# A change to a kernel

A Trainium2 kernel in raw Bass. Each change is traced through the code before it is run; then its result is given, and at the end why.

## The inputs

From the reference program:

~~~python
kernel_name = 'mk_xattn_seq_d4_seqx_r4_9c9aa0'
~~~

The reference program's inputs, by name, type and shape:

~~~text
x: float32 [8, 100, 512]
ctx_2048: float32 [8, 361, 512]
mask_BxS2_ik0: int32 [8, 361]
mask_Bx1xSxS2_ff0: float32 [8, 1, 100, 361]
L0_xattn_q_w: float32 [512, 512]
L0_xattn_q_b: float32 [512]
L0_xattn_kv_w: float32 [512, 1024]
L0_xattn_kv_b: float32 [1024]
L0_xattn_out_w: float32 [512, 512]
L0_xattn_out_b: float32 [512]
L0_xattn_postnorm_w: float32 [512]
L0_xattn_mlp_w1: float32 [512, 2048]
L0_xattn_mlp_b1: float32 [2048]
L0_xattn_mlp_w2: float32 [2048, 512]
L0_xattn_mlp_b2: float32 [512]
L1_xattn_ln1_w: float32 [512]
L1_xattn_ln1_b: float32 [512]
L1_xattn_ln2_w: float32 [512]
L1_xattn_ln2_b: float32 [512]
L1_xattn_maa_x: float32 [512]
L1_xattn_maa_w: float32 [512]
L1_xattn_maa_k: float32 [512]
L1_xattn_maa_v: float32 [512]
L1_xattn_maa_r: float32 [512]
L1_xattn_maa_g: float32 [512]
L1_xattn_maa_w1: float32 [512, 160]
L1_xattn_maa_w2: float32 [5, 32, 512]
L1_xattn_time_decay: float32 [512]
L1_xattn_decay_w1: float32 [512, 64]
L1_xattn_decay_w2: float32 [64, 512]
L1_xattn_faaaa: float32 [32, 16, 1]
L1_xattn_Wr: float32 [512, 512]
L1_xattn_Wk: float32 [512, 512]
L1_xattn_Wv: float32 [512, 512]
L1_xattn_Wg: float32 [512, 512]
L1_xattn_Wo: float32 [512, 512]
L1_xattn_gn_w: float32 [512]
L1_xattn_gn_b: float32 [512]
L1_xattn_fmaa_k: float32 [512]
L1_xattn_fmaa_r: float32 [512]
L1_xattn_fWk: float32 [512, 512]
L1_xattn_fWr: float32 [512, 512]
L1_xattn_fWv: float32 [512, 512]
L2_xattn_ln1_scale: float32 [512]
L2_xattn_ln1_offset: float32 [512]
L2_xattn_wq1: float32 [512, 2048]
L2_xattn_bq1: float32 [2048]
L2_xattn_wk1: float32 [512, 2048]
L2_xattn_bk1: float32 [2048]
L2_xattn_wv1: float32 [512, 2048]
L2_xattn_bv1: float32 [2048]
L2_xattn_wo1: float32 [2048, 512]
L2_xattn_bo1: float32 [512]
L2_xattn_bias_k1: float32 [1, 1, 16, 128]
L2_xattn_bias_v1: float32 [1, 1, 16, 128]
L2_xattn_ln2_scale: float32 [512]
L2_xattn_ln2_offset: float32 [512]
L2_xattn_wq2: float32 [512, 2048]
L2_xattn_bq2: float32 [2048]
L2_xattn_wk2: float32 [512, 2048]
L2_xattn_bk2: float32 [2048]
L2_xattn_wv2: float32 [512, 2048]
L2_xattn_bv2: float32 [2048]
L2_xattn_wo2: float32 [2048, 512]
L2_xattn_bo2: float32 [512]
L2_xattn_bias_k2: float32 [1, 1, 16, 128]
L2_xattn_bias_v2: float32 [1, 1, 16, 128]
L2_xattn_ln_mlp_scale: float32 [512]
L2_xattn_ln_mlp_offset: float32 [512]
L2_xattn_w_fc1: float32 [512, 2048]
L2_xattn_b_fc1: float32 [2048]
L2_xattn_w_fc2: float32 [2048, 512]
L2_xattn_b_fc2: float32 [512]
L3_xattn_Wq: float32 [512, 512]
L3_xattn_bq: float32 [512]
L3_xattn_Wk: float32 [512, 128]
L3_xattn_bk: float32 [128]
L3_xattn_Wv: float32 [512, 128]
L3_xattn_bv: float32 [128]
L3_xattn_Wo: float32 [512, 512]
L3_xattn_bo: float32 [512]
L3_xattn_gamma: float32 [512]
L3_xattn_beta: float32 [512]
~~~

## The kernel

This version passes the check below. Parts that the changes do not touch are left out, as marked.

~~~python
from contextlib import ExitStack
import concourse.bass as bass
from concourse import mybir
F32 = mybir.dt.float32
F32R = mybir.dt.float32r
I32 = mybir.dt.int32
ALU = mybir.AluOpType
ACT = mybir.ActivationFunctionType
AX = mybir.AxisListType
P = 128
B, L, D = 8, 100, 512
S = 361
KT = D // P
HALF = 4 * L
# ... lines 15 to 20 left out
F_MLP = 2048
FT = F_MLP // P
# ... lines 23 to 30 left out
def product(pe, out, a, b, cut_a, cut_b, start, stop):
    pe.matmul(out, cut_a(a.hi), cut_b(b.hi), start=start, stop=False)
    pe.matmul(out, cut_a(a.hi), cut_b(b.lo), start=False, stop=False)
    return pe.matmul(out, cut_a(a.lo), cut_b(b.hi), start=False, stop=stop)
def at(batch, events, event, back=0):
    return events * (batch + 2 - back) + event + 1
class Semaphores:
    def __init__(self, nc):
        self.nc, self.taken, self.ended = nc, [], []
    def take(self, name):
        self.taken.append(self.nc.alloc_semaphore(name))
        return self.taken[-1]
# ... lines 43 to 70 left out
def column(k, name, j=0, n=1, rows=slice(0, P)):
    tile, first, _ = PARAM_AT[name]
    return k.params[rows, tile, first + j:first + j + n]
def setup(nc, k, ins, ctx):
    k.ident = ctx.enter_context(nc.sbuf_tensor("ident", [P, P], F32))
# ... lines 76 to 79 left out
    k.X = ctx.enter_context(nc.sbuf_tensor("X", [L, B, D], F32))
    k.states = ctx.enter_context(nc.sbuf_tensor("states", [P, KT, 2, B], F32))
    with ExitStack() as own:
        own.callback(k.sems.end_phase)
        rows = own.enter_context(nc.sbuf_tensor("param_rows", [P, len(PARAM_TILES), P], F32))
# ... lines 85 to 87 left out
        zeroed = k.sems.take("rows_zeroed")
        blank = k.sems.take("ident_blank")
        ready = k.sems.take("ident_ready")
        loaded = k.sems.take("params_loaded")
        k.x_loaded = k.sems.take("x_loaded")
        turned = k.sems.take("params_turned")
        copied = k.sems.take("params_copied")
# ... lines 95 to 104 left out
        def _(pool):
# ... lines 106 to 108 left out
            pool.memset(k.ident[:], 0.0).then_inc(blank, 1)
# ... lines 110 to 113 left out
        def _(sp):
            sp.dma_start(k.X[:], ins["x"].rearrange("b l d -> l b d")).then_inc(k.x_loaded, 16)
# ... lines 116 to 145 left out
def layer0_attention(nc, k, ins, ctx):
    x, context, mask = ins["x"], ins["ctx_2048"], ins["mask_BxS2_ik0"]
    k.ctxT = {part: nc.dram_tensor(f"ctxT_{part}", [B, P, KT, S], F32R, kind="Internal").ap() for part in ("hi", "lo")}
    def sem(name):
        return k.sems.take(name)
    with ExitStack() as own:
        own.callback(k.sems.end_phase)
        def sb(name, shape, dt=F32):
            return own.enter_context(nc.sbuf_tensor(name, shape, dt))
# ... lines 155 to 160 left out
        hT = [Split(own, nc, f"hT{s}", [P, KT, N0]) for s in range(2)]
# ... lines 162 to 171 left out
        sums = [sb(f"sums{s}", [L, H0]) for s in range(2)]
# ... lines 173 to 257 left out
        def _(pe):
# ... lines 259 to 261 left out
            with pe.Fori(0, B // 2) as i:
                for s in range(2):
# ... lines 264 to 304 left out
                    def turn(h):
                        pe.wait_ge(exped, at(b, H0, h))
                        pe.wait_ge(probsT_copied, at(b, H0, h - 2))
                        for j in range(NT0):
                            mm = pe.transpose(ps_probsT[h % 2][0:T0, j * L:(j + 1) * L],
                                              probs[h % 4][:, j * T0:(j + 1) * T0], k.ident[0:L, 0:L])
                        mm.then_inc(turned, 1)
# ... lines 312 to 328 left out
        def _(act):
# ... lines 330 to 338 left out
            with act.Fori(0, B // 2) as i:
                for s in range(2):
                    b = 2 * i + s
                    act.wait_ge(ctxT_stored[s], 32 * (i + 1))
                    for t in range(KT):
                        act.wait_ge(tile_done, at(b, TILES, t))
                        act.activation(own_T[s][:, t, :], work[bank_of(t)][:, S:S + L], ACT.Copy)
                        hT[s].round(act, lambda x: x[:, t, :], work[bank_of(t)][:, 0:N0]).then_inc(rounded, 1)
                    for m in range(KT):
                        tile = KT + 1 + m
                        act.wait_ge(tile_done, at(b, TILES, tile))
                        act.activation(keysT[:, m, :], work[bank_of(tile)][:, 0:N0], ACT.Identity,
                                       scale=1.0 / DH0, bias=keys_bias[:, m:m + 1]).then_inc(act_copied, 1)
                    def copy_probsT(h):
                        act.wait_ge(turned, at(b, H0, h))
                        act.wait_ge(attended, at(b, H0, h - 2))
                        act.activation(probsT[h % 2][:].rearrange("p j l -> p (j l)"),
                                       ps_probsT[h % 2][0:T0, 0:NT0 * L], ACT.Copy).then_inc(probsT_copied, 1)
                    for h in range(H0):
                        act.wait_ge(maxed, at(b, H0, h))
                        act.activation(probs[h % 4][:], probs[h % 4][:], ACT.Exp, bias=neg_max[:, h:h + 1],
                                       accum_out=sums[s][:, h:h + 1]).then_inc(exped, 1)
# ... lines 361 to 364 left out
        def _(dve):
# ... lines 366 to 377 left out
            dve.tensor_scalar(keys_bias[:], column(k, "kv_b_keys", 0, KT), 1.0 / DH0, None, ALU.mult)
# ... lines 379 to 382 left out
            with dve.Fori(0, B // 2) as i:
                for s in range(2):
                    b = 2 * i + s
                    for t in range(KT):
                        dve.wait_ge(rounded, at(b, KT, t))
                        hT[s].rest(dve, lambda x: x[:, t, :], work[bank_of(t)][:, 0:N0]).then_inc(dve_copied, 1)
                    dve.wait_ge(tile_done, at(b, TILES, KT))
                    for j in range(4):
                        r = slice(DH0 * j, DH0 * (j + 1))
                        last = dve.tensor_tensor(
                            q_heads[r, j:H0:4, :], work[bank_of(KT)][r, 0:HALF].rearrange("p (m l) -> p m l", m=KT),
                            column(k, "L0_xattn_q_b", 0, KT, rows=r).unsqueeze(2).broadcast_to([DH0, KT, L]), ALU.add)
                    last.then_inc(dve_copied, 1)
                    for j in range(NT0):
                        tile = 2 * KT + 1 + j
                        dve.wait_ge(tile_done, at(b, TILES, tile))
                        dve.tensor_tensor(values[:, j, :], work[bank_of(tile)][0:T0, :], v_bias[0:T0, 1:2 * D:2],
                                          ALU.add).then_inc(dve_copied, 1)
# ... lines 401 to 404 left out
                    for h in range(H0):
                        dve.wait_ge(scored, at(b, H0, h))
                        dve.wait_ge(turned, at(b, H0, h - 4))
                        dve.tensor_tensor(probs[h % 4][:], ps_scores[h % 2][0:L, 0:N0], mask_add[s][:], ALU.add
                                          ).then_inc(shifted, 1)
                        dve.wait_ge(shifted, at(b, H0, h))
                        dve.tensor_reduce(neg_max[:, h:h + 1], probs[h % 4][:], AX.X, ALU.max, negate=True
                                          ).then_inc(maxed, 1)
                    dve.wait_ge(exped, at(b, H0, H0 - 1))
                    dve.reciprocal(rsum[:], sums[s][:]).then_inc(inverted, 1)
# ... lines 415 to 419 left out
class Tiles:
    def __init__(self, k, name, banks, stages):
        self.filled = k.sems.take(f"{name}_filled")
        self.emptied = {"a": k.sems.take(f"{name}_act_emptied"),
                        "d": k.sems.take(f"{name}_dve_emptied")}
        self.banks = banks
# ... lines 426 to 433 left out
    def bank(self, stage, j):
        return self.banks[(self.first[stage] + j) % len(self.banks)]
    def wait_free(self, pe, stage, j):
        before = self.first[stage] + j - len(self.banks)
# ... lines 438 to 440 left out
    def wait_filled(self, eng, stage, j):
        eng.wait_ge(self.filled, self.first[stage] + j + 1)
    def wait_out(self, eng, stage, tiles=None):
        last = {}
        for j in (range(self.size[stage]) if tiles is None else tiles):
            e, n = self.by[self.first[stage] + j]
            last[e] = max(last.get(e, 0), n)
# ... lines 448 to 451 left out
def psum_banks(nc, ctx, name, n):
    return [ctx.enter_context(nc.psum_tensor(f"{name}{i}", [P, 512], F32)) for i in range(n)]
def half_tokens(t, tile, half):
    return t[:, tile, half * HALF:(half + 1) * HALF]
def turn_tokens(pe, k, tiles, stage, src, ready):
    for half in range(HALVES):
        for t in range(KT):
            j = half * KT + t
            tiles.wait_free(pe, stage, j)
            for c in range(4):
# ... lines 462 to 464 left out
                mm = pe.transpose(tiles.bank(stage, j)[:, c * L:(c + 1) * L],
                                  src[:, b, t * P:(t + 1) * P], k.ident[0:L, 0:L])
            mm.then_inc(tiles.filled, 1)
def project_tokens(pe, tiles, stage, lhs, weights, n_k, ready=None):
    for b in range(B):
        tiles.wait_free(pe, stage, b)
        if ready is not None:
# ... lines 472 to 475 left out
        mm.then_inc(tiles.filled, 1)
def round_tiles(act, tiles, stage, split, whole, rounded):
    for j in range(2 * KT):
        half, t = divmod(j, KT)
        tiles.wait_out(act, stage, [j])
        split.round(act, lambda x: half_tokens(x, t, half), half_tokens(whole, t, half)).then_inc(rounded, 1)
def split_tiles(dve, split, whole, rounded):
    for j in range(2 * KT):
        half, t = divmod(j, KT)
        dve.wait_ge(rounded, j + 1)
        split.rest(dve, lambda x: half_tokens(x, t, half), half_tokens(whole, t, half))
# ... lines 487 to 490 left out
def norm_half_dve(dve, k, src, dst, stats, eps, half, n):
# ... lines 492 to 503 left out
    dve.tensor_scalar(stats.shifted[:, r], stats.mean_var[:, r, 1], eps, None, ALU.add).then_inc(sem["shifted"], 1)
# ... lines 505 to 514 left out
def norm_stats(nc, ctx, name):
    def sb(what, shape):
        return ctx.enter_context(nc.sbuf_tensor(f"{name}_{what}", shape, F32))
# ... lines 518 to 523 left out
def norm_features(nc, k, ctx, name, dst, scale, offset, eps, split=None, state=None, add_row=None):
    def tile_of(t, half):
        if state is None:
            return by_batch(half_tokens(dst, t, half))
        return prev_tokens(dst, t, half, 1)
    with ExitStack() as own:
# ... lines 530 to 532 left out
        tiles = Tiles(k, name, psum_banks(nc, own, f"{name}_ps", 8), [("T", 2 * KT, "ad")])
        n0 = k.norms
        k.norms += HALVES
        loaded = k.sems.take(f"{name}_loaded")
        row = own.enter_context(nc.sbuf_tensor(f"{name}_row", [L, D], F32)) if add_row is not None else None
        rounded = k.sems.take(f"{name}_rounded")
        block = own.enter_context(nc.Block())
        @block.sync
        def _(sp):
            if row is not None:
                sp.dma_start(row[:], add_row.partition_broadcast(L)).then_inc(loaded, 16)
        @block.gpsimd
        def _(pool):
            k.sems.clear_ended(pool)
            for half in range(HALVES):
                invert_half_pool(pool, k, stats, half, n0 + half)
            if state is not None:
                pool.tensor_copy(dst[:, :, :, 0], k.states[:, :, state, :])
            if row is not None:
                pool.wait_ge(loaded, 16)
                for b in range(B):
                    pool.wait_ge(k.stat_sem["normed"], 4 * n0 + b + 1)
                    pool.tensor_tensor(k.X[:, b, :], k.X[:, b, :], row[:], ALU.add)
        @block.tensor
        def _(pe):
            turn_tokens(pe, k, tiles, "T", N, lambda b: pe.wait_ge(k.stat_sem["normed"], 4 * n0 + b + 1))
        @block.scalar
        def _(act):
            for j in tiles.mine("a", "T"):
                half, t = divmod(j, KT)
                tiles.wait_filled(act, "T", j)
                act.activation(tile_of(t, half), by_batch(tiles.bank("T", j)[:, 0:HALF]), ACT.Identity,
                               bias=column(k, offset, t), scale=column(k, scale, t)).then_inc(tiles.emptied["a"], 1)
            if split is not None:
                round_tiles(act, tiles, "T", split, dst, rounded)
        @block.vector
        def _(dve):
            for half in range(HALVES):
                norm_half_dve(dve, k, k.X, N, stats, eps, half, n0 + half)
            for j in tiles.mine("d", "T"):
                half, t = divmod(j, KT)
                tiles.wait_filled(dve, "T", j)
                dve.tensor_scalar(tile_of(t, half), by_batch(tiles.bank("T", j)[:, 0:HALF]), column(k, scale, t),
                                  column(k, offset, t), ALU.mult, ALU.add).then_inc(tiles.emptied["d"], 1)
            if split is not None:
                split_tiles(dve, split, dst, rounded)
def load_features(sp, dst, src, sem):
    sp.dma_start(dst[:], src.rearrange("(k p) n -> p k n", p=P)).then_inc(sem, 16)
def mlp(nc, k, ctx, name, hT, w1, w2, bias1, func):
# ... lines 582 to 588 stand in the diff
    with ExitStack() as own:
        own.callback(k.sems.end_phase)
        up_w = Split(own, nc, f"{name}_up", [P, KT, F_MLP])
        down_w = Split(own, nc, f"{name}_down", [P, FT, D])
# ... lines 593 to 600 stand in the diff
        filled = k.sems.take(f"{name}_filled")
        activated = k.sems.take(f"{name}_activated")
# ... lines 603 to 610 stand in the diff
                return up_w, lambda x: x[:, :, cols], lambda x: x[:].rearrange("p (k n) -> p k n", k=KT)
            return down_w, lambda x: x[:, c * CHUNK:(c + 1) * CHUNK, :], lambda x: x[:].rearrange("p (f n) -> p f n", n=D)
        @block.sync
        def _(sp):
            up = w1.rearrange("(k p) n -> p k n", p=P)
            down = w2.rearrange("(f p) n -> p f n", p=P)
            for n, (kind, c) in enumerate(pieces):
                if n >= STAGES:
                    sp.wait_ge(w_split, n - STAGES + 1)
                _, cut, view = piece_of(kind, c)
                sp.dma_start(view(staged[n % STAGES]), cut(up if kind == "up" else down)
                             ).then_inc(loaded[n % STAGES], 16)
        @block.gpsimd
        def _(pool):
# ... lines 625 to 660 stand in the diff
                n = pieces.index((kind, c))
# ... lines 662 to 667 stand in the diff
                if half == 0:
                    if c + 1 < CHUNKS:
                        round_piece("up", c + 1)
                    round_piece("down", c)
                for f in range(CHUNK):
                    n = step * CHUNK + f
# ... lines 674 to 685 stand in the diff
                n = pieces.index((kind, c))
# ... lines 687 to 692 stand in the diff
                if half == 0:
                    if c + 1 < CHUNKS:
                        split_piece("up", c + 1)
                    split_piece("down", c)
                for f in range(CHUNK):
# ... lines 698 to 708 stand in the diff
        def sb(name, shape):
            return own.enter_context(nc.sbuf_tensor(name, shape, F32))
        out_w = sb("out_w", [P, KT, D])
        out_b = sb("out_b", [L, D])
        mlp_b2 = sb("mlp_b2", [L, D])
        attT = sb("attT", [P, KT, B * L])
        Y = sb("Y", [L, B, D])
        hT = sb("l0_whole", [P, KT, B * L])
        square = sb("square", [L, D])
        sum_squares = sb("sum_squares", [L, B])
        mean_square = sb("mean_square", [L, B])
        inverse = sb("inverse", [L, B])
        tiles = Tiles(k, "l0o", psum_banks(nc, own, "l0o_ps", 8),
                      [("attT", 2 * KT, "ad"), ("out", B, "d"), ("hT", 2 * KT, "ad")])
        loaded = k.sems.take("l0o_loaded")
        residual = k.sems.take("l0o_residual")
        squared = k.sems.take("l0o_squared")
        meaned = k.sems.take("l0o_meaned")
        inverted = k.sems.take("l0o_inverted")
        normed = k.sems.take("l0o_normed")
        rounded = k.sems.take("l0o_rounded")
        block = own.enter_context(nc.Block())
        @block.sync
        def _(sp):
            load_features(sp, out_w, ins["L0_xattn_out_w"], loaded)
            sp.dma_start(out_b[:], ins["L0_xattn_out_b"].partition_broadcast(L)).then_inc(loaded, 16)
            sp.dma_start(mlp_b2[:], ins["L0_xattn_mlp_b2"].partition_broadcast(L)).then_inc(loaded, 16)
        @block.tensor
        def _(pe):
            turn_tokens(pe, k, tiles, "attT", k.ATT, lambda b: None)
            pe.wait_ge(loaded, 48)
            project_tokens(pe, tiles, "out", attT, out_w, KT,
                           lambda b: tiles.wait_out(pe, "attT", range((b // 4) * KT, (b // 4 + 1) * KT)))
            turn_tokens(pe, k, tiles, "hT", Y, lambda b: pe.wait_ge(normed, b + 1))
        @block.gpsimd
        def _(pool):
            k.sems.clear_ended(pool)
            pool.wait_ge(loaded, 48)
            for b in range(B):
                pool.tensor_tensor(Y[:, b, :], k.X[:, b, :], out_b[:], ALU.add).then_inc(residual, 1)
            for half in range(HALVES):
                r = slice(4 * half, 4 * half + 4)
# ... lines 751 to 753 left out
            for b in range(B):
                pool.wait_ge(residual, b + 1)
                pool.tensor_tensor(k.X[:, b, :], k.X[:, b, :], mlp_b2[:], ALU.add)
        @block.scalar
        def _(act):
            for j in tiles.mine("a", "attT"):
                tiles.wait_filled(act, "attT", j)
                act.activation(half_tokens(attT, j % KT, j // KT), tiles.bank("attT", j)[:, 0:HALF], ACT.Copy
# ... lines 762 to 768 left out
            for j in tiles.mine("a", "hT"):
                tiles.wait_filled(act, "hT", j)
                act.activation(half_tokens(hT, j % KT, j // KT), tiles.bank("hT", j)[:, 0:HALF], ACT.Copy,
                               scale=column(k, "L0_xattn_postnorm_w", j % KT)).then_inc(tiles.emptied["a"], 1)
            round_tiles(act, tiles, "hT", split, hT, rounded)
        @block.vector
        def _(dve):
            for j in tiles.mine("d", "attT"):
                tiles.wait_filled(dve, "attT", j)
                dve.tensor_copy(half_tokens(attT, j % KT, j // KT), tiles.bank("attT", j)[:, 0:HALF]
                                ).then_inc(tiles.emptied["d"], 1)
            for half in range(HALVES):
                for c in range(4):
# ... lines 782 to 784 left out
                    dve.tensor_tensor(Y[:, b, :], Y[:, b, :], tiles.bank("out", b)[0:L, :], ALU.add
# ... lines 786 to 788 left out
                dve.tensor_scalar(mean_square[:, r], sum_squares[:, r], 1.0 / D, 1e-6, ALU.mult, ALU.add
# ... lines 790 to 795 left out
            for j in tiles.mine("d", "hT"):
                tiles.wait_filled(dve, "hT", j)
                dve.tensor_scalar(half_tokens(hT, j % KT, j // KT), tiles.bank("hT", j)[:, 0:HALF],
                                  column(k, "L0_xattn_postnorm_w", j % KT), None, ALU.mult
                                  ).then_inc(tiles.emptied["d"], 1)
            split_tiles(dve, split, hT, rounded)
# ... lines 802 to 810 left out
def turn_weight(pe, k, tiles, stage, src, ready):
    for t in range(KT):
# ... lines 813 to 815 left out
        for m in range(KT):
            mm = pe.transpose(tiles.bank(stage, t)[:, m * P:(m + 1) * P], src[:, m, t * P:(t + 1) * P], k.ident[:])
        mm.then_inc(tiles.filled, 1)
def copy_weight(tiles, engine, eng, stage, dst):
    for t in tiles.mine(engine, stage):
        tiles.wait_filled(eng, stage, t)
        if engine == "a":
            eng.activation(dst[:, t, :], tiles.bank(stage, t)[:], ACT.Copy).then_inc(tiles.emptied["a"], 1)
        else:
            eng.tensor_copy(dst[:, t, :], tiles.bank(stage, t)[:]).then_inc(tiles.emptied["d"], 1)
def project_features(pe, tiles, stage, weights, src, n_k, ready=None):
    for m in range(KT):
        for half in range(HALVES):
            j = m * HALVES + half
            tiles.wait_free(pe, stage, j)
            if ready is not None:
# ... lines 832 to 835 left out
            mm.then_inc(tiles.filled, 1)
def layer1_mixing(nc, k, ins, ctx, xa, T):
    with ExitStack() as own:
        own.callback(k.sems.end_phase)
        def sb(name, shape):
            return own.enter_context(nc.sbuf_tensor(name, shape, F32))
        def sem(name):
            return k.sems.take(name)
# ... lines 844 to 864 left out
        tiles = Tiles(k, "l1m", psum_banks(nc, own, "l1m_ps", 8), stages)
# ... lines 866 to 888 left out
        def _(pe):
            pe.wait_ge(small, 16 * 8)
            for half in range(HALVES):
                for part in range(2):
                    j = 2 * half + part
                    tiles.wait_free(pe, "t", j)
                    for t in range(KT):
# ... lines 896 to 899 left out
                        mm = pe.matmul(tiles.bank("t", j)[0:n, 0:HALF], w1[:, t, rows],
                                       half_tokens(mixed[0], t, half), start=(t == 0), stop=(t == KT - 1))
                    mm.then_inc(tiles.filled, 1)
            for n, f in enumerate(BRANCHES):
                W = n - 1
# ... lines 905 to 915 left out
                if f == "w":
                    for half in range(HALVES):
                        tiles.wait_free(pe, "decay1", half)
                        pe.wait_ge(completed, 2 * KT * (n + 1))
                        for t in range(KT):
                            mm = pe.matmul(tiles.bank("decay1", half)[0:L_DECAY, 0:HALF], dw1[:, t, :],
                                           half_tokens(m_in, t, half), start=(t == 0), stop=(t == KT - 1))
                        mm.then_inc(tiles.filled, 1)
# ... lines 924 to 932 left out
        def _(act):
# ... lines 934 to 941 left out
            for n, f in enumerate(BRANCHES):
                if f == "w":
# ... lines 944 to 948 left out
                    for j in range(2 * KT):
# ... lines 950 to 952 left out
                        act.activation(w, by_batch(tiles.bank("decay2", j)[:, 0:HALF]), ACT.Exp,
                                       bias=column(k, "L1_xattn_time_decay", m)).then_inc(tiles.emptied["a"], 1)
                        tiles.wait_out(act, "decay2", [j])
                        act.activation(w, w, ACT.Exp, scale=-1.0)
                else:
                    copy_weight(tiles, "a", act, f"W{f}", turned[(n - 1) % 2])
                    for j in range(2 * KT):
                        m, half = divmod(j, HALVES)
                        tiles.wait_filled(act, f"out_{f}", j)
                        act.activation(half_tokens(T[f], m, half), tiles.bank(f"out_{f}", j)[:, 0:HALF],
                                       ACT.Silu if f == "g" else ACT.Copy).then_inc(tiles.emptied["a"], 1)
# ... lines 964 to 992 left out
        def _(pool):
            k.sems.clear_ended(pool)
            for n, f in enumerate(BRANCHES):
                for j in range(2 * KT):
# ... lines 997 to 999 left out
                    pool.tensor_tensor(dst, dst, prev_tokens(xa, m, half, 1), ALU.add).then_inc(completed, 1)
def layer1_scan(nc, k, ins, ctx, T, yT):
    context = ins["ctx_2048"]
    GATHER = 4
    with ExitStack() as own:
        own.callback(k.sems.end_phase)
        def sb(name, shape):
            return own.enter_context(nc.sbuf_tensor(name, shape, F32))
        def sem(name):
            return k.sems.take(name)
# ... lines 1010 to 1052 left out
        def _(dve):
            dve.sem_inc(keyed, 2 * N1)
            dve.sem_inc(scanned, 2 * N1)
            ident = k.ident[:].rearrange("p (h t) -> p h t", t=N1)
# ... lines 1057 to 1070 left out
            with dve.Fori(0, KT) as m:
                for t in range(N1 + 1):
# ... lines 1073 to 1080 left out
                    if t > 0:
# ... lines 1082 to 1085 left out
                        dve.tensor_tensor_scan(
                            state[u % 2][:].rearrange("p b l -> p (b l)"),
                            T["w"][:, bass.ds(m, 1), :, :].squeeze(1).rearrange("p b l -> p (b l)"),
                            kv[u % 2][:].rearrange("p b l -> p (b l)"), 0.0, ALU.mult, ALU.add).then_inc(scanned, 1)
        @block.scalar
        def _(act):
# ... lines 1092 to 1097 left out
            with act.Fori(0, KT) as m:
                act.wait_ge(received, at(m, N1, -1))
                act.activation(r_tile[:], T["r"][:, bass.ds(m, 1), :].squeeze(1), ACT.Copy).then_inc(r_copied, 1)
# ... lines 1101 to 1105 left out
                act.activation(yT[:, bass.ds(m, 1), :].squeeze(1).rearrange("p (h n) -> p h n", h=HALVES),
                               ps_y[:, :, 0:HALF], ACT.Copy).then_inc(y_copied, 1)
# ... lines 1108 to 1133 left out
def layer1_output(nc, k, ins, ctx, T, yT):
    with ExitStack() as own:
        own.callback(k.sems.end_phase)
        def sb(name, shape):
            return own.enter_context(nc.sbuf_tensor(name, shape, F32))
        def sem(name):
            return k.sems.take(name)
# ... lines 1141 to 1151 left out
        added = sem("l1o_added")
# ... lines 1153 to 1164 left out
        def _(pe):
            turn_weight(pe, k, tiles, "Wo", natural, lambda: pe.wait_ge(loaded, 16))
            for stage, weights, src, ready in (
                    ("own", k.same_head, own_key, lambda j: pe.wait_ge(keyed, KT + j // HALVES + 1)),
                    ("mean", head_mean, yT, lambda j: pe.wait_ge(added, j + 1)),
                    ("var", head_mean, square, lambda j: pe.wait_ge(squared, j + 1))):
                for j in range(2 * KT):
                    tiles.wait_free(pe, stage, j)
                    ready(j)
                    pe.matmul(tiles.bank(stage, j)[:, 0:HALF], weights[:], tile_of(src, j), start=True, stop=True
                              ).then_inc(tiles.filled, 1)
# ... lines 1176 to 1179 left out
        def _(act):
# ... lines 1181 to 1188 left out
            for j in range(2 * KT):
                act.wait_ge(scaled, j + 1)
                m = j // HALVES
                act.activation(tile_of(yT, j), tile_of(yT, j), ACT.Identity, scale=column(k, "L1_xattn_gn_w", m),
                               bias=column(k, "L1_xattn_gn_b", m)).then_inc(offset, 1)
        @block.gpsimd
        def _(pool):
            k.sems.clear_ended(pool)
            for j in range(2 * KT):
                tiles.wait_out(pool, "own", [j])
                pool.tensor_tensor(tile_of(yT, j), tile_of(yT, j), tile_of(square, j), ALU.add).then_inc(added, 1)
# ... lines 1200 to 1212 left out
                tiles.wait_filled(dve, "own", j)
                dve.tensor_tensor(tile_of(square, j), tiles.bank("own", j)[:, 0:HALF], tile_of(T["v"], j), ALU.mult
                                  ).then_inc(tiles.emptied["d"], 1)
# ... lines 1216 to 1228 left out
def layer1_channel_mix(nc, k, ins, ctx, xc):
    with ExitStack() as own:
        own.callback(k.sems.end_phase)
        def sb(name, shape):
            return own.enter_context(nc.sbuf_tensor(name, shape, F32))
        def sem(name):
            return k.sems.take(name)
# ... lines 1236 to 1291 left out
        def _(dve):
# ... lines 1293 to 1298 left out
            for dst, mix in ((xk, "L1_xattn_fmaa_k"), (xr, "L1_xattn_fmaa_r")):
                for t in range(KT):
                    dve.scalar_tensor_tensor(by_batch(dst[:, t, :]), by_batch(sx[:, t, :]), column(k, mix, t),
                                             xc[:, t, :, 1:PREV], ALU.mult, ALU.add).then_inc(mixed, 1)
# ... lines 1303 to 1309 left out
def layer1(nc, k, ins, ctx):
    with ExitStack() as own:
        def sb(name, shape):
            return own.enter_context(nc.sbuf_tensor(name, shape, F32))
# ... lines 1314 to 1331 left out
UNITS = QUAD * G2
# ... lines 1333 to 1349 left out
def layer2_attention(nc, k, ins, ctx, layer, hT):
    w = {n: ins[f"L2_xattn_{n}{layer}"] for n in WEIGHTS2}
    W = G2 * DH2
    with ExitStack() as own:
        own.callback(k.sems.end_phase)
        def sb(name, shape):
            return own.enter_context(nc.sbuf_tensor(f"{name}_layer{layer}", shape, F32))
        def split(name, shape):
            return Split(own, nc, f"{name}_layer{layer}", shape)
        def sem(name):
            return k.sems.take(f"{name}_layer{layer}")
        staged = [sb(f"staged{i}", [P, KT, W]) for i in range(2)]
# ... lines 1362 to 1374 left out
        sums = sb("sums2", [L, UNITS])
# ... lines 1376 to 1420 left out
        def _(sp):
            with sp.Fori(0, N_GROUPS) as group:
                cols = bass.ds(group * W, W)
                for m, n in enumerate(WEIGHTS2):
# ... lines 1425 to 1427 left out
                    sp.dma_start(staged[m % 2][:], src).then_inc(w_loaded[n], 16)
# ... lines 1429 to 1458 left out
        def _(pe):
# ... lines 1460 to 1462 left out
            with pe.Fori(0, N_GROUPS) as group:
                with pe.Fori(0, HALVES) as half:
# ... lines 1465 to 1500 left out
                    def turn(x):
                        pe.wait_ge(scaled, at(r, UNITS, x))
                        pe.wait_ge(turned_copied, at(r, UNITS, x - 2))
                        for n in range(NT2):
                            mm = pe.transpose(ps_turned[x % 2][0:T2, n * L:(n + 1) * L],
                                              probs[x % 4][:, n * T2:(n + 1) * T2], k.ident[0:L, 0:L])
                        mm.then_inc(turned, 1)
# ... lines 1508 to 1557 left out
        def _(act):
# ... lines 1559 to 1565 left out
            with act.Fori(0, N_GROUPS) as group:
# ... lines 1567 to 1571 left out
                for m, n in enumerate(WEIGHTS2):
                    act.wait_ge(w_loaded[n], 16 * (group + 1))
                    for t in range(KT):
                        weights[n].round(act, lambda x: x[:, t, :], staged[m % 2][:, t, :]).then_inc(w_rounded, 1)
                with act.Fori(0, HALVES) as half:
                    r = HALVES * group + half
                    def copy_key(c, j):
# ... lines 1579 to 1581 left out
                        if j == 0:
                            act.wait_ge(grouped, group + 1)
                            act.activation(keysT[c % 2][:, :, 0], group_key_bias[:], ACT.Copy).then_inc(key_placed, 1)
# ... lines 1585 to 1589 left out
                    for x in range(UNITS + 1):
                        c, j = unit_of(x)
                        if x < UNITS:
                            act.wait_ge(maxed, at(r, UNITS, x))
                            act.wait_ge(turned, at(r, UNITS, x - 4))
                            act.activation(probs[x % 4][:, 0:KEYS2], ps_scores[x % 2][0:L, 0:KEYS2], ACT.Exp,
                                           bias=neg_max[:, x:x + 1], accum_out=sums[:, x:x + 1]).then_inc(exped, 1)
                        if c + 1 < QUAD:
                            copy_key(c + 1, j)
                        if x > 0:
                            act.wait_ge(turned, at(r, UNITS, x - 1))
                            act.activation(probsT[(x - 1) % 2][:].rearrange("p n l -> p (n l)"),
                                           ps_turned[(x - 1) % 2][0:T2, 0:NT2 * L], ACT.Copy).then_inc(turned_copied, 1)
# ... lines 1603 to 1605 left out
        def _(dve):
# ... lines 1607 to 1611 left out
            dve.tensor_tensor(key_bias[:], column(k, f"L2_xattn_bias_k{layer}", 0, H2),
                              column(k, f"L2_xattn_bk{layer}", 0, H2), ALU.subtract).then_inc(biased, 1)
            with dve.Fori(0, N_GROUPS) as group:
                wait_group_before(dve, group)
                for m, n in enumerate(WEIGHTS2):
                    for t in range(KT):
                        dve.wait_ge(w_rounded, 4 * KT * (group + 1) + KT * m + t + 1)
                        weights[n].rest(dve, lambda x: x[:, t, :], staged[m % 2][:, t, :]).then_inc(w_split, 1)
                with dve.Fori(0, HALVES) as half:
                    r = HALVES * group + half
                    def copy_values(c, j):
# ... lines 1623 to 1627 left out
                        dve.tensor_tensor(values[c % 2][:, j, :], bank("v", c, j)[0:T2, :],
                                          value_bias[:, min(j, 1), :], ALU.add).then_inc(dve_copied, 1)
                    def copy_output(c):
                        wait_done(dve, r, "out", c)
                        x = k.X[:, bass.ds(QUAD * half + c, 1), :].squeeze(1)
                        dve.tensor_tensor(x, x, bank("out", c)[0:L, :], ALU.add).then_inc(dve_copied, 1)
                    dve.wait_ge(grouped, group + 1)
                    for j in range(G2):
                        wait_done(dve, r, "q", j)
                        dve.tensor_scalar(qT[:, j, :], bank("q", j)[:, 0:HALF], group_q_bias[:, j:j + 1],
                                          DH2 ** -0.5, ALU.add, ALU.mult).then_inc(dve_copied, 1)
                    for j in range(NT2):
                        copy_values(0, j)
                    for x in range(UNITS + 1):
                        c, j = unit_of(x)
                        if x < UNITS:
# ... lines 1644 to 1647 left out
                            dve.reciprocal(inverse[:, x:x + 1], sums[:, x:x + 1]).then_inc(inverted, 1)
# ... lines 1649 to 1659 left out
def layer2(nc, k, ins, ctx):
    for layer in (1, 2):
        with ExitStack() as own:
            hT = Split(own, nc, f"l2_hT{layer}", [P, KT, B * L])
# ... lines 1664 to 1669 left out
    with ExitStack() as own:
        hT = Split(own, nc, "l2_hTm", [P, KT, B * L])
# ... lines 1672 to 1679 left out
def layer3_queries(nc, k, ins, ctx, queries):
    with ExitStack() as own:
# ... lines 1682 to 1688 left out
        loaded = k.sems.take("l3q_loaded")
        grouped = k.sems.take("l3q_grouped")
        rounded = k.sems.take("l3q_rounded")
# ... lines 1692 to 1699 left out
        def _(pe):
            turn_tokens(pe, k, tiles, "xT", k.X, lambda b: None)
            pe.wait_ge(grouped, KT)
            for half in range(HALVES):
                tiles.wait_out(pe, "xT", range(half * KT, (half + 1) * KT))
                for g in range(Q3):
# ... lines 1706 to 1710 left out
                    mm.then_inc(tiles.filled, 1)
        @block.scalar
        def _(act):
# ... lines 1714 to 1717 left out
            for j in tiles.mine("a", "q"):
                tiles.wait_filled(act, "q", j)
                act.activation(half_tokens(whole, j % Q3, j // Q3), tiles.bank("q", j)[:, 0:HALF], ACT.Identity,
                               bias=column(k, "L3_xattn_bq", j % Q3)).then_inc(tiles.emptied["a"], 1)
            round_tiles(act, tiles, "q", queries, whole, rounded)
        @block.vector
        def _(dve):
# ... lines 1725 to 1732 left out
            for j in tiles.mine("d", "q"):
                tiles.wait_filled(dve, "q", j)
                dve.tensor_scalar(half_tokens(whole, j % Q3, j // Q3), tiles.bank("q", j)[:, 0:HALF],
                                  column(k, "L3_xattn_bq", j % Q3), None, ALU.add).then_inc(tiles.emptied["d"], 1)
            split_tiles(dve, queries, whole, rounded)
def layer3_attention(nc, k, ins, ctx, queries, attT):
    BLOCKS = 3
    PAIRS = KV3 // 2
# ... lines 1741 to 1753 left out
    with ExitStack() as own:
        own.callback(k.sems.end_phase)
        def sb(name, shape, dt=F32):
            return own.enter_context(nc.sbuf_tensor(name, shape, dt))
        def sem(name):
            return k.sems.take(name)
# ... lines 1760 to 1799 left out
        copied_act, copied_dve = sem("copied_act3"), sem("copied_dve3")
# ... lines 1801 to 1803 left out
        def wait_probsT(eng, h):
            eng.wait_ge(copied_act, h // 2 + 1)
            if h:
                eng.wait_ge(copied_dve, (h + 1) // 2)
# ... lines 1808 to 1831 left out
        def _(pool):
# ... lines 1833 to 1843 left out
            for b in range(B):
# ... lines 1845 to 1850 left out
                pool.tensor_tensor(cT[s][:, :, 0:S], cT_parts[0][:], cT_parts[1][:], ALU.add).then_inc(cT_summed, 1)
# ... lines 1852 to 1867 left out
        def _(pe):
# ... lines 1869 to 1895 left out
            def turn(h):
                pe.wait_ge(exped, h + 1)
                if h >= 2:
                    wait_probsT(pe, h - 2)
                for j in range(NT3):
                    mm = pe.transpose(ps_turned[h % 2][0:T3, j * L:(j + 1) * L],
                                      probs[h % PROBS][:, j * T3:(j + 1) * T3], k.ident[0:L, 0:L])
                mm.then_inc(turned, 1)
# ... lines 1904 to 1978 left out
        def _(dve):
# ... lines 1980 to 1982 left out
            def copy_values(b):
# ... lines 1984 to 1987 left out
                bias = v_bias[0:T3, :].rearrange("p (m e d) -> p m e d", m=PAIRS, e=2)
# ... lines 1989 to 2032 left out
def layer3_output(nc, k, ins, ctx, attT, out):
    with ExitStack() as own:
        own.callback(k.sems.end_phase)
        def sb(name, shape):
            return own.enter_context(nc.sbuf_tensor(name, shape, F32))
# ... lines 2038 to 2105 left out
def program(nc, ins, out):
    k = Shared()
    k.sems = Semaphores(nc)
    with ExitStack() as ctx:
        setup(nc, k, ins, ctx)
        statistics_semaphores(nc, k, ctx)
        with ExitStack() as own:
            hT = Split(own, nc, "l0_hT", [P, KT, B * L])
# ... lines 2114 to 2137 left out
~~~

## The check

Each version is built for the chip and then run in the instruction-level simulator with its race detector on. The run must end, and the outputs must be finite and agree with the reference within bounds. A version can fail by a data race, a semaphore race, a deadlock, NaN or inf, wrong values, a read of memory that it has not written, or a refusal by the build. The simulator fills memory that was never written with NaN and refuses most reads of bytes that still belong to an earlier tile.

## Change 1, to the kernel above

~~~diff
--- before.py
+++ after.py
@@ -582,7 +582,9 @@
     CHUNK = 2
     CHUNKS = FT // CHUNK
     STEPS = HALVES * CHUNKS
-    STAGES = 4
+    STAGES = KT
+    UP = 3
+    ADD_AT = {(1, 0): [0], (1, 1): [1, 2], (2, 0): [3]}
     pieces = [("up", 0)]
     for c in range(CHUNKS):
         pieces += [("up", c + 1)] * (c + 1 < CHUNKS) + [("down", c)]
@@ -593,8 +595,9 @@
         staged = [own.enter_context(nc.sbuf_tensor(f"{name}_staged{i}", [P, CHUNK * D], F32)) for i in range(STAGES)]
         g = [own.enter_context(nc.sbuf_tensor(f"{name}_g{i}", [P, HALF], F32)) for i in range(2)]
         gT = [Split(own, nc, f"{name}_gT{i}", [P, CHUNK, HALF]) for i in range(2)]
-        banks = psum_banks(nc, own, f"{name}_ps", 4)
-        sums = psum_banks(nc, own, f"{name}_sums", 4)
+        banks = psum_banks(nc, own, f"{name}_ps", UP)
+        sums = psum_banks(nc, own, f"{name}_sums", KT)
+        ps_token = psum_banks(nc, own, f"{name}_token", 1)
         loaded = [k.sems.take(f"{name}_loaded{i}") for i in range(STAGES)]
         w_rounded = k.sems.take(f"{name}_w_rounded")
         w_split = k.sems.take(f"{name}_w_split")
@@ -603,8 +606,13 @@
         g_rounded = k.sems.take(f"{name}_g_rounded")
         g_split = k.sems.take(f"{name}_g_split")
         used = k.sems.take(f"{name}_used")
+        copied_act = k.sems.take(f"{name}_copied_act")
+        copied_dve = k.sems.take(f"{name}_copied_dve")
+        token_turned = k.sems.take(f"{name}_token_turned")
         added = k.sems.take(f"{name}_added")
         block = own.enter_context(nc.Block())
+        def token_bank(b):
+            return ps_token[0] if b <= 4 else banks[b - 5]
         def piece_of(kind, c):
             if kind == "up":
                 cols = slice(c * CHUNK * P, (c + 1) * CHUNK * P)
@@ -625,36 +633,60 @@
             k.sems.clear_ended(pool)
         @block.tensor
         def _(pe):
-            def make(step):
+            def make(step, f):
                 half, c = divmod(step, CHUNKS)
-                if half == 0:
+                if half == 0 and f == 0:
                     pe.wait_ge(w_split, pieces.index(("up", c)) + 1)
-                for f in range(CHUNK * c, CHUNK * (c + 1)):
-                    n = half * FT + f
-                    if n >= 4:
-                        pe.wait_ge(activated, n - 3)
-                    for t in range(KT):
-                        mm = product(pe, banks[n % 4][:, 0:HALF], up_w, hT, lambda x: x[:, t, f * P:(f + 1) * P],
-                                     lambda x: half_tokens(x, t, half), start=(t == 0), stop=(t == KT - 1))
-                    mm.then_inc(filled, 1)
+                n = step * CHUNK + f
+                if n >= UP:
+                    pe.wait_ge(activated, n - UP + 1)
+                col = (CHUNK * c + f) * P
+                for t in range(KT):
+                    mm = product(pe, banks[n % UP][:, 0:HALF], up_w, hT, lambda x: x[:, t, col:col + P],
+                                 lambda x: half_tokens(x, t, half), start=(t == 0), stop=(t == KT - 1))
+                mm.then_inc(filled, 1)
             def use(step):
                 half, c = divmod(step, CHUNKS)
                 if half == 0:
                     pe.wait_ge(w_split, pieces.index(("down", c)) + 1)
                 pe.wait_ge(g_split, CHUNK * (step + 1))
-                for b in range(4):
-                    if half > 0 and c == 0:
-                        pe.wait_ge(added, 4 * (half - 1) + b + 1)
+                if half > 0 and c == 0:
+                    pe.wait_ge(copied_act, KT // 2 * half)
+                    pe.wait_ge(copied_dve, KT // 2 * half)
+                for m in range(KT):
                     for f in range(CHUNK):
-                        mm = product(pe, sums[b][0:L, :], gT[step % 2], down_w, lambda x: x[:, f, b * L:(b + 1) * L],
-                                     lambda x: x[:, CHUNK * c + f, :],
+                        mm = product(pe, sums[m][:, 0:HALF], down_w, gT[step % 2],
+                                     lambda x: x[:, CHUNK * c + f, m * P:(m + 1) * P], lambda x: x[:, f, :],
                                      start=(c == 0 and f == 0), stop=(c == CHUNKS - 1 and f == CHUNK - 1))
                 mm.then_inc(used, 1)
+            def turn(b):
+                half, c = divmod(b, 4)
+                if c == 0:
+                    pe.wait_ge(copied_act, KT // 2 * (half + 1))
+                    pe.wait_ge(copied_dve, KT // 2 * (half + 1))
+                out = token_bank(b)
+                if b and out is ps_token[0]:
+                    pe.wait_ge(added, b if half == 0 else 4)
+                for m in range(KT):
+                    mm = pe.transpose(out[0:L, m * P:(m + 1) * P], staged[m][:, c * L:(c + 1) * L], k.ident[:])
+                mm.then_inc(token_turned, 1)
             for step in range(STEPS):
-                make(step)
+                make(step, 0)
+                if step == CHUNKS + 1:
+                    turn(0)
+                if step == CHUNKS + 2:
+                    turn(3)
+                make(step, 1)
+                if step == CHUNKS + 1:
+                    turn(1)
                 if step > 0:
                     use(step - 1)
+                if step == CHUNKS + 1:
+                    turn(2)
             use(STEPS - 1)
+            pe.wait_ge(activated, CHUNK * STEPS)
+            for b in range(4, B):
+                turn(b)
         @block.scalar
         def _(act):
             def round_piece(kind, c):
@@ -662,6 +694,12 @@
                 weight, cut, view = piece_of(kind, c)
                 act.wait_ge(loaded[n % STAGES], 16 * (n // STAGES + 1))
                 weight.round(act, cut, view(staged[n % STAGES])).then_inc(w_rounded, 1)
+            def copy_sums(act, steps):
+                act.wait_ge(used, steps)
+                if steps > CHUNKS:
+                    act.wait_ge(token_turned, 4)
+                for m in range(0, KT, 2):
+                    act.activation(staged[m][:, 0:HALF], sums[m][:, 0:HALF], ACT.Copy).then_inc(copied_act, 1)
             round_piece("up", 0)
             for step in range(STEPS):
                 half, c = divmod(step, CHUNKS)
@@ -674,12 +712,15 @@
                     act.wait_ge(filled, n + 1)
                     if n >= 2:
                         act.wait_ge(g_split, n - 1)
-                    act.activation(g[n % 2][:], banks[n % 4][:, 0:HALF], func, bias=column(k, bias1, CHUNK * c + f)
+                    act.activation(g[n % 2][:], banks[n % UP][:, 0:HALF], func, bias=column(k, bias1, CHUNK * c + f)
                                    ).then_inc(activated, 1)
                     act.wait_ge(activated, n + 1)
                     if step >= 2:
                         act.wait_ge(used, step - 1)
                     gT[step % 2].round(act, lambda x: x[:, f, :], g[n % 2][:]).then_inc(g_rounded, 1)
+                if step > 0 and step % CHUNKS == 0:
+                    copy_sums(act, step)
+            copy_sums(act, STEPS)
         @block.vector
         def _(dve):
             def split_piece(kind, c):
@@ -687,6 +728,16 @@
                 weight, cut, view = piece_of(kind, c)
                 dve.wait_ge(w_rounded, n + 1)
                 weight.rest(dve, cut, view(staged[n % STAGES])).then_inc(w_split, 1)
+            def copy_sums(steps):
+                dve.wait_ge(used, steps)
+                if steps > CHUNKS:
+                    dve.wait_ge(token_turned, 4)
+                for m in range(1, KT, 2):
+                    dve.tensor_copy(staged[m][:, 0:HALF], sums[m][:, 0:HALF]).then_inc(copied_dve, 1)
+            def add(b):
+                dve.wait_ge(token_turned, b + 1)
+                x = k.X[:, b, :]
+                dve.tensor_tensor(x, x, token_bank(b)[0:L, :], ALU.add).then_inc(added, 1)
             split_piece("up", 0)
             for step in range(STEPS):
                 half, c = divmod(step, CHUNKS)
@@ -698,11 +749,14 @@
                     n = step * CHUNK + f
                     dve.wait_ge(g_rounded, n + 1)
                     gT[step % 2].rest(dve, lambda x: x[:, f, :], g[n % 2][:]).then_inc(g_split, 1)
-                if c == CHUNKS - 1:
-                    dve.wait_ge(used, step + 1)
-                    for b in range(4):
-                        x = k.X[:, 4 * half + b, :]
-                        dve.tensor_tensor(x, x, sums[b][0:L, :], ALU.add).then_inc(added, 1)
+                    if half > 0:
+                        for b in ADD_AT.get((c, f), ()):
+                            add(b)
+                if step > 0 and c == 0:
+                    copy_sums(step)
+            copy_sums(STEPS)
+            for b in range(4, B):
+                add(b)
 def layer0_output(nc, k, ins, ctx, split):
     with ExitStack() as own:
         own.callback(k.sems.end_phase)
~~~

### Trace

**Step 1. The hunks, in order.**
- Constants: `STAGES = KT` (still 4), `UP = 3`, and `ADD_AT` placing adds of batches 0 to 3.
- PSUM: `banks` 4 to 3, `sums` stays 4, one new `ps_token`.
- Semaphores `copied_act`, `copied_dve`, `token_turned`; helper `token_bank`.
- PE: `make(step, f)` does one column block; `use` now produces feature-major sums `[128, 400]` in `sums[m]`; `turn(b)` transposes `staged[m]` columns into a token bank; the schedule is interleaved.
- ACT: `copy_sums` copies even `m` from `sums` to `staged`; `g` reads `banks[n % UP]`.
- DVE: `copy_sums` copies odd `m`; `add(b)` adds a token bank into `k.X`; the old adds after `used` are removed.

**Step 2. Constants and PSUM space.** `F_MLP = 2048` and `P = 128` give FT = 16, CHUNKS = 8 and, with two halves of the eight batches, STEPS = 16. Banks: 3 + 4 + 1 = 8, the same as 4 + 4 before, and each is one 2 KiB bank of the eight. `staged` keeps size `CHUNK * D` = 1024 floats; the copies use columns 0:400. No SBUF growth.

**Step 3. The ring of three up banks.** Do `make` and ACT agree? For n, PE waits `activated >= n - 2`; the previous user of `banks[n % 3]` is n-3, whose read brings `activated` to n-2. At n=3 the wait is 1, at n=17 it is 15, at n=31 it is 29. ACT reads `banks[n % UP]` after `filled >= n+1`. The index agrees on both sides. With `col = (CHUNK * c + f) * P` the weight columns equal the old `f * P` range. The `up` weight wait stands only at f = 0, half 0, and f = 1 belongs to the same piece, later on the same queue.

**Step 4. The new `use` product.** lhsT is `down_w` at `[:, CHUNK*c+f, m*P:(m+1)*P]`, 128 by 128; rhs is `gT[:, f, :]`, 128 by 400. The output is 128 features by 400 tokens, 1600 bytes of one bank. `start` is true only for c = 0, f = 0, and `product` applies it to its first matmul only. Each m has its own bank, so no group's `first_mm` clears another's bits. The Trainium skill says that clearing covers the whole bank in the written quadrants, which is harmless here. `stop` falls at c = 7, f = 1. The hi/lo terms are the same three with sides exchanged.

**Step 5. May `staged` be overwritten at step 8?** `copy_sums(act, 8)` waits `used >= 8`. `use(7)` waited for `w_split >= pieces.index(("down", 7)) + 1` = 16, and each split waited `w_rounded`, which waited `loaded`. Sixteen pieces exist, so all DMA writes, ACT reads and DVE reads of `staged` have finished before either engine's copies. The chain also covers ACT's writes against DVE's reads.

**Step 6. `sums` between halves.** `use(8)`, the first of half 1, waits `copied_act >= 2` and `copied_dve >= 2`. Act copies m = 0, 2 and DVE m = 1, 3, each incrementing once. All four banks are therefore read before `start` overwrites them. ACT and DVE touch different banks, and PE is held off meanwhile.

**Step 7. Run of PE at steps 8 to 10: can it lock?**
- Step 8: `make` n=16 and 17 wait `activated` 14 and 15; `use(7)` needs `g_split` 16, from step 7. ACT's n=16 and 17 need `used >= 7`, given by `use(6)` in step 7. Both engines then copy.
- Step 9: n=18 needs `activated` 16. `turn(0)` needs both copies at 2, available since ACT and DVE need only `used` 8 and n=17. n=19 needs `activated` 17. `turn(1)` needs `added` 1: DVE at (c,f) = (1,0) needs `g_rounded` 19, which ACT gives from `filled` 19, already issued. `use(8)` needs `g_split` 18, done in DVE step 8.
- `turn(2)` needs `added` 2. DVE at (1,1) needs `g_rounded` 20, from `filled` 20, issued before `turn(1)`; `add(1)` needs `token_turned` 2. `add(2)` then waits for `turn(2)`, which needs only `add(1)`.
- Step 10: n=20 needs `activated` 18; `turn(3)` needs `added` 3; DVE at (2,0) needs `g_rounded` 21 from `filled` 21, issued before. ACT n=20 needs `used` 9, from `use(8)`.

Every wait is met by something earlier in this order.

**Step 8. `ps_token` reuse.** `turn(b)` for b = 1..3 waits `added >= b`, so `add(b-1)` has read the bank. `turn(4)` takes `added >= 4`, after `add(3)`. `turn(0)` meets an untouched bank.

**Step 9. The second copies and the tail.** `copy_sums(16)` waits `used` 16 and `token_turned` 4. The four turns of half 0 thus finished reading `staged[m]`; matmuls complete in program order, so one increment on the last transpose covers the earlier ones. PE waits `activated` 32, so ACT has read every up bank, before `turn(5..7)` write `banks[0..2]`. `turn(4)` waits for 4 and 4 copies, the totals. DVE copies before `add(4)`, so there is no cycle: copies, turn, add.

**Step 10. Operands and values of `turn`.** Input `staged[m][:, c*L:(c+1)*L]` is F32 `[128, 100]`, output `[0:100, m*128:(m+1)*128]`, identity `k.ident[:]`, 128 by 128 F32. Four blocks fill the 512 columns that `add` reads on rows 0:100, so nothing unwritten is read. Token column c = b mod 4 within half b // 4 matches `half_tokens`, and feature block m matches the `down_w` columns. `add` has one PSUM and one SBUF input, which is legal for VectorE.

**Step 11. The removed block.** It took `used >= step + 1` and the `added` waits in `use`. X is now updated from token banks instead, under `token_turned`; the hazard on `sums` moved to the `copied` waits. Each b from 0 to 7 is added once: 0; 1, 2; 3; then 4 to 7. New semaphores each have one incrementing engine, so no wait can be met by a rival increment. The bodies of `take` and `end_phase` are not fully printed; three more names follow the same route.

**Step 12. Forecast.** No fault was found. The riskiest new access is the second overwrite of `staged[m]` while PE could still be transposing half 0; `act.wait_ge(token_turned, 4)` and its DVE twin close it. The next riskiest, the tail's reuse of up banks, is closed by `pe.wait_ge(activated, CHUNK * STEPS)`. The version is expected to pass.

Verdict before the run: it passes the check (chance of passing: 91 in 100).

### Result

The version passed the check. It also gave the right result on a Trainium2 chip.

## Why change 1 passed

A near version deadlocked:

~~~text
DeadlockException: Deadlock detected!
simulate(): machine quiescent with 52 timeline(s) still parked — deadlock:
  core 0 I-2879: parked on SemWait { wait: SyncWait { sync_type: semaphore, id: 165, ant_name: Some("l0mlp_added"), wait_mode: sem_ge_imm, wait_value: Some(3), wait_reg: None }, receive_overhead_ns: 29 }
  core 0 I-2898: parked on Devi
~~~

From that version to this one:

~~~diff
--- before.py
+++ after.py
@@ -585,4 +585,5 @@
     STAGES = KT
     UP = 3
+    ADD_AT = {(1, 0): [0], (1, 1): [1, 2], (2, 0): [3]}
     pieces = [("up", 0)]
     for c in range(CHUNKS):
@@ -749,12 +750,9 @@
                     dve.wait_ge(g_rounded, n + 1)
                     gT[step % 2].rest(dve, lambda x: x[:, f, :], g[n % 2][:]).then_inc(g_split, 1)
+                    if half > 0:
+                        for b in ADD_AT.get((c, f), ()):
+                            add(b)
                 if step > 0 and c == 0:
                     copy_sums(step)
-                if half > 0 and c == 1:
-                    add(0)
-                    add(1)
-                if half > 0 and c == 2:
-                    add(2)
-                    add(3)
             copy_sums(STEPS)
             for b in range(4, B):
~~~

The version was most likely to break where PE, ACT and DVE wait on one another in half 1. PE's queue puts `turn(3)` between `make(10, 0)` (n = 20) and `make(10, 1)` (n = 21), and `turn(3)` waits `added >= 3`.

The near version ran `add(2)`, the increment that brings `added` to 3, after the f loop of c = 2. DVE then first needed `g_rounded >= 22`, hence ACT's n = 21 and `filled >= 22`, which `make(10, 1)` gives behind the parked `turn(3)`. That closes a cycle. The message names `l0mlp_added` with wait value 3, which matches `turn(3)`; the engine is not printed, but no other wait on `added` in `mlp` takes the value 3, so the parked instruction is this PE wait.

Here `ADD_AT` and the `add(b)` call inside the f loop put `add(2)` at (1, 1). It needs `g_rounded >= 20` and `token_turned >= 3`. Both come from work PE issues before `turn(3)`: `make(9, 1)` and `turn(2)`. `add(3)` at (2, 0) needs `g_rounded >= 21`, whose `filled >= 21` comes from `make(10, 0)`, and `turn(3)`.

The deciding rule comes from the code: each in-order queue's wait must be met by work that does not stand behind that wait.

The trace in hindsight. Step 7 decided it. It followed `turn(1)`, `turn(2)` and `turn(3)` against the DVE adds and got `added` 3 from `add(2)`, which follows `turn(2)` in step 9; the wait of `turn(3)` for that value is where the near version deadlocked.

No step about the change itself is false; one remark in step 11 is, since the body of `take` is printed whole and only `end_phase` is left out. The recounted values hold: `activated` 14 and 15 for n = 16 and 17, `g_split` 18 for `use(8)`, `used` 9 for n = 20.

For `end_phase` and these new semaphores, the simulator pass settles the doubt of step 11 for the check, and the chip run gave the right result.

To carry over. When instructions that wait on another engine are slotted into the middle of a software-pipelined step, check that each increment they need is issued on the other engine without first needing a tile that the waiting engine produces later in the same step.
